# A change to a kernel

A Trainium2 kernel in raw Bass. Each change is traced through the code before it is run; then its result is given, and at the end why.

## The inputs

From the reference program:

~~~python
kernel_name = 'mk_conv_preact_d1_conv_nchw128_r2_c775bd'
_drawn_inputs = setup_inputs
def setup_inputs(seed: int=0):
    np.random.seed(seed)
    _w = jnp.asarray
    def _rec_inputs():
        import jax
        import jax.numpy as jnp
        _gk = jax.random.key(seed)
        x = -0.0002091 + 1 * jax.random.normal(jax.random.fold_in(_gk, 1), (32, 64, 56, 56), jnp.float32)
        return x
    x = _rec_inputs()
    def _L0_conv_setup():
        import jax, jax.numpy as jnp
        import numpy as np
        from jax import lax
        BN_EPS = 1e-05
        W_BITS = 8
        def quantize_weight(w, bits):
            qmax = 2.0 ** (bits - 1) - 1.0
            scale = jnp.max(jnp.abs(w)) / qmax
            wq = jnp.round(w / scale) * scale
            return w + lax.stop_gradient(wq - w)
        def conv3x3(x, w, b):
            y = lax.conv_general_dilated(x, w, window_strides=(1, 1), padding=((1, 1), (1, 1)), dimension_numbers=('NCHW', 'OIHW', 'NCHW'))
            return y + b[None, :, None, None]
        def batchnorm(x, gamma, beta):
            mu = jnp.mean(x, axis=(0, 2, 3), keepdims=True)
            var = jnp.var(x, axis=(0, 2, 3), keepdims=True)
            xhat = (x - mu) * lax.rsqrt(var + BN_EPS)
            return gamma[None, :, None, None] * xhat + beta[None, :, None, None]
        key = jax.random.key(seed)
        ks = jax.random.split(key, 5)
        N, C, H, W = (32, 64, 56, 56)
        x = jax.random.normal(ks[0], (N, C, H, W), dtype=jnp.float32)
        w1 = jax.random.normal(ks[1], (C, C, 3, 3), dtype=jnp.float32) * 0.05
        b1 = jax.random.normal(ks[2], (C,), dtype=jnp.float32) * 0.01
        w2 = jax.random.normal(ks[3], (C, C, 3, 3), dtype=jnp.float32) * 0.05
        b2 = jax.random.normal(ks[4], (C,), dtype=jnp.float32) * 0.01
        return {'x': x, 'w1': w1, 'b1': b1, 'gamma1': jnp.ones((C,), jnp.float32), 'beta1': jnp.zeros((C,), jnp.float32), 'w2': w2, 'b2': b2, 'gamma2': jnp.ones((C,), jnp.float32), 'beta2': jnp.zeros((C,), jnp.float32)}
    _L0_conv_all = _L0_conv_setup()
    _L0_conv_in = {k: v for k, v in _L0_conv_all.items() if k in ('w1', 'b1', 'gamma1', 'beta1', 'w2', 'b2', 'gamma2', 'beta2')}
    del _L0_conv_all
    return {'x': x, 'L0_conv_w1': _L0_conv_in['w1'], 'L0_conv_b1': _L0_conv_in['b1'], 'L0_conv_gamma1': _L0_conv_in['gamma1'], 'L0_conv_beta1': _L0_conv_in['beta1'], 'L0_conv_w2': _L0_conv_in['w2'], 'L0_conv_b2': _L0_conv_in['b2'], 'L0_conv_gamma2': _L0_conv_in['gamma2'], 'L0_conv_beta2': _L0_conv_in['beta2']}
def setup_inputs(seed=0):
    import zlib
    import numpy as np
    out = dict(_drawn_inputs(seed))
    spreads = {'L0_conv_gamma1': (1.0, 0.2),
     'L0_conv_beta1': (0.0, 0.1),
     'L0_conv_gamma2': (1.0, 0.2),
     'L0_conv_beta2': (0.0, 0.1)}
    factors = {}
    for name, (base, spread) in spreads.items():
        noise = np.random.default_rng([zlib.crc32(name.encode()), seed]).standard_normal(out[name].shape)
        drawn = base * np.exp(spread * noise) if base else spread * noise
        out[name] = jnp.asarray(drawn.astype(out[name].dtype))
    for name, factor in factors.items():
        out[name] = (out[name] * factor).astype(out[name].dtype)
    return out
~~~

## The kernel

This version passes the check below. Parts that the changes do not touch are left out, as marked.

~~~python
from contextlib import ExitStack
import concourse.bass as bass
from concourse import mybir
F32 = mybir.dt.float32
F16 = mybir.dt.float16
BF16 = mybir.dt.bfloat16
U32 = mybir.dt.uint32
ALU = mybir.AluOpType
ACT = mybir.ActivationFunctionType
AX = mybir.AxisListType
P = 128
GN_EPS = 1e-5
# ... lines 13 to 16 left out
GN_GAIN = GN_SCALE * 2.0 ** 0.5
BN_SCALE = 64.0
def conv_block_kernel(nc, x, w1, b1, g1, be1, w2, b2, g2, be2, out):
    NIMG, C, H, W = x.shape
    assert C == 64 and H == 56 and W == 56 and NIMG == 32
# ... lines 22 to 29 stand in the diff
    NT = C * 9
    RES = 13
    SPILL = NP - RES
    LEAD = 2
    NJ = 2
    NPC = 5
    BUF = (0, 1, 2, 1)
    GN_CHUNK = 8 * W
    NGN = PIX // GN_CHUNK
    PAIR2 = [*range(SPILL, NP), *range(SPILL)]
    SLOT2 = [t + SPILL if t < RES - SPILL else t - (RES - SPILL) for t in range(NP)]
    PAIR3 = [*PAIR2[SPILL:2 * SPILL], PAIR2[NP - 1], *PAIR2[2 * SPILL:NP - 1], *PAIR2[:SPILL]]
    SLOT3 = [*SLOT2[SPILL:2 * SPILL], None, *SLOT2[2 * SPILL:NP - 1], *SLOT2[SPILL:2 * SPILL]]
# ... lines 43 to 49 stand in the diff
    ACT_MADE = [*((t, j) for t in range(3) for j in range(1, 4)), (4, None)]
    SUMMED = [(4, 0), (4, 2), (4, 3)] + [(t, q) for t in range(5, 13) for q in (1, 0, 2, 3)] + [(13, 0), (13, 2), (14, 0), (14, 2), (15, 0)]
    BN_PLAN = {4: [(0, 0)], 5: [(0, 1), (0, 2)], 6: [(0, 3), (1, 0)], 7: [(1, 1), (1, 2)], 8: [(1, 3), (2, 0)],
               9: [(2, 1), (2, 2)], 10: [(2, 3), (3, 0)], 11: [(3, 1), (3, 2)], 12: [(3, 3)],
               14: [(4, 1), (13, 1), (13, 3), (14, 1)], 15: [(14, 3), (15, 1), (15, 2), (15, 3)]}
    BN_ORDER = [[r for t in sorted(BN_PLAN) for r in BN_PLAN[t]], [(t, q) for t in range(NP) for q in range(NQ)]]
    BN_GROUPS = ((16, 23, 24), (16, 32, 48, 60, 63, 64))
    assert sorted([*SUMMED, *BN_ORDER[0]]) == BN_ORDER[1]
    SPILL_AT = (6, 8, 10)
    LOAD_BEHIND = {0: (5,), 1: (6,), 2: (7, 8), 3: (9, 10), 4: (11,), 5: (12,)}
    with ExitStack() as ctx:
        def sb(name, shape, dt):
            return ctx.enter_context(nc.sbuf_tensor(name, shape, dt))
        def psum(name, shape, dt):
# ... lines 64 to 79 stand in the diff
        identf = part(C)[0:C]
        identb = part(C // 2).bitcast(BF16)[0:C]
        wabsb = part(P)[0:C]
        par_rows = part(P)[0:32]
        ones = part(P)
        idx = part(32)
        idxt = part(32)
        eye = part(32)
        neg_half = part(1)
# ... lines 89 to 97 stand in the diff
        wstat = sb("wstat", [P, 4], F32)
        qscale = sb("qscale", [P, 2], F32)
        evac_scale = sb("evac_scale", [P, 2], F32)
        pow2 = sb("pow2", [P, 2], F32)
        pabs = sb("pabs", [P, 2], F32)
        warm = sb("warm", [P, 1], F32)
        gn_tup = sb("gn_tup", [P, 2, NGN, 6], F32)
        gn_mv = sb("gn_mv", [P, 2, 2], F32)
        gn_swap = sb("gn_swap", [P, 2, 2], F32)
        gn_sum = sb("gn_sum", [P, 2, 2], F32)
        gn_tmp = sb("gn_tmp", [P, 2, 6], F32)
        gn_sd = sb("gn_sd", [P, 1], F32)
        gn_s_all = sb("gn_s_all", [P, NP], F32)
        gn_b_all = sb("gn_b_all", [P, NP], F32)
        skip_s = sb("skip_s", [P, NP], F32)
        skip_b = sb("skip_b", [P, NP], F32)
        bn_tup = sb("bn_tup", [P, 4 * 2 * NQ, 6], F32)
        bn_mv = sb("bn_mv", [P, 2], F32)
        bn_acc = [sb(f"bn_acc{n}", [P, 2], F32) for n in (1, 2)]
        bn_w = sb("bn_w", [P, 2, 12], F32)
        bn_affine = sb("bn_affine", [P, 2, 2], F32)
        bn_sd = sb("bn_sd", [P, 2], F32)
        conv_ps = psum("conv_ps", [P, 3, 2, 512], F32)
        stat_ps = psum("stat_ps", [P, 512], F32)
        wt_ps = psum("wt_ps", [P, 2 * 512], BF16)
# ... lines 123 to 138 left out
        wmat_ready = sem("wmat_ready")
# ... lines 140 to 151 left out
        act_ready = sem("act_ready")
        direct_act = [sem(f"direct_act{n}") for n in (1, 2)]
        hi_ready = [sem(f"hi_ready{n}") for n in (1, 2)]
        lo_ready = [sem(f"lo_ready{n}") for n in (1, 2)]
        round_done = [sem(f"round_done{n}") for n in (1, 2)]
        evacuated = [sem(f"evacuated{n}") for n in (1, 2)]
# ... lines 158 to 161 left out
        bn_step = [sem(f"bn_step{n}") for n in (1, 2)]
        bn_sums = [sem(f"bn_sums{n}") for n in (1, 2)]
        bn_combined = [sem(f"bn_combined{n}") for n in (1, 2)]
        bn_chain = [sem(f"bn_chain{n}") for n in (1, 2)]
# ... lines 166 to 172 stand in the diff
        y2_loaded = [sem(f"y2_loaded{n}") for n in range(SPILL)]
        skip_coef = sem("skip_coef")
        x3_loaded = [sem(f"x3_loaded{b}") for b in range(4)]
        u_ready = sem("u_ready")
        sum_ready = sem("sum_ready")
        last_affine = sem("last_affine")
        out_ready = sem("out_ready")
        first_stored = [sem(f"first_stored{n}") for n in range(SPILL + 1)]
        out_stored = sem("out_stored")
        A1, B1, A2 = bn_w[:, 0, 8:9], bn_w[:, 0, 9:10], bn_w[:, 1, 8:9]
# ... lines 183 to 198 stand in the diff
            return split[:, t % 2, 0]
        def lo_of(t):
# ... lines 201 to 210 stand in the diff
        params_ps = stat_ps[:, C:C + 6]
        combined_ps = stat_ps[:, CH + 8:CH + 10]
        def bank_of(ph, t, q, a):
            if (ph, t, q) == (1, NP - 1, NQ - 1):
                return (stat_ps[:, :], wt_ps[:, :].bitcast(F32))[a]
            return conv_ps[:, BUF[q], a]
# ... lines 217 to 232 stand in the diff
            for n in range(NGN):
                cols = slice(n * GN_CHUNK, (n + 1) * GN_CHUNK)
                sp.dma_start(slots[:, 0, cols], pair_view(x, 0)[:, cols]).then_inc(x0_loaded[n], 16)
            def load_in_quarters(t):
                n = PIX // 4
                for k in range(4):
                    sp.dma_start(slots[:, t, k * n:(k + 1) * n], pair_view(x, t)[:, k * n:(k + 1) * n]).then_inc(x_loaded[t], 16)
            for t in range(1, 4):
                load_in_quarters(t)
# ... lines 242 to 254 stand in the diff
                    load_in_quarters(later)
                if t in SPILL_AT:
                    n = SPILL_AT.index(t)
                    sp.wait_ge(bn_seen[0], BN_ORDER[0].index((n, NQ - 1)) + 1)
                    sp.dma_start(y1_spill[n], slots[:, n]).then_inc(y1_spilled[n], 16)
                if t - 1 in SPILL_AT:
                    n = SPILL_AT.index(t - 1)
                    sp.wait_ge(y1_spilled[n], 16)
                    sp.dma_start(slots[:, n, 0:PIX], pair_view(x, RES + n)).then_inc(x_loaded[RES + n], 16)
            for t in range(SPILL):
                sp.wait_ge(evacuated[1], NQ * (t + 1))
                sp.dma_start(y2_spill[t], slots[:, SLOT2[t], 0:PIX]).then_inc(y2_spilled[t], 16)
            for t in range(SPILL):
                sp.wait_ge(evacuated[1], NQ * (t + SPILL + 1))
                sp.wait_ge(bn_seen[1], NQ * (t + 1))
                sp.wait_ge(y2_spilled[t], 16)
                sp.dma_start(slots[:, SLOT2[NP - SPILL + t]], y1_spill[t]).then_inc(y1_loaded[t], 16)
            sp.wait_ge(evacuated[1], NQ * (2 * SPILL + 1))
            sp.wait_ge(lo_ready[1], NQ)
            sp.dma_start(x3_buffers[3], pair_view(x, PAIR3[3])).then_inc(x3_loaded[3], 16)
            sp.wait_ge(lo_ready[1], NQ * NP)
            sp.dma_start(x3_buffers[0], pair_view(x, PAIR3[0])).then_inc(x3_loaded[0], 16)
            sp.wait_ge(round_done[1], NQ * (NP - 1))
            sp.dma_start(x3_buffers[1], pair_view(x, PAIR3[1])).then_inc(x3_loaded[1], 16)
            sp.wait_ge(round_done[1], NQ * NP)
            sp.dma_start(x3_buffers[2], pair_view(x, PAIR3[2])).then_inc(x3_loaded[2], 16)
            for u in range(NP):
                dst = pair_view(out, PAIR3[u])
# ... lines 283 to 295 stand in the diff
            def evacuation_scale(n):
                pool.wait_ge(qscale_ready, n + 1)
                nc.gpsimd.tensor_scalar(evac_scale[:, n:n + 1], qscale[:, n:n + 1],
                                        1.0 / (GN_SCALE, BN_SCALE)[n], None, ALU.mult).then_inc(evac_scale_ready, 1)
# ... lines 300 to 303 left out
            nc.gpsimd.memset(wmat[1][:, :, :], 0.0).then_inc(consts_set, 1)
# ... lines 305 to 311 left out
            for a in range(4):
                rows = slice(32 * a, 32 * a + 32)
                for h in range(2):
                    cols = slice(C * h + 32 * (a % 2), C * h + 32 * (a % 2) + 32)
                    nc.gpsimd.tensor_scalar(bn_avg[rows, cols], eye[rows, :], 0.5 / (NP * NQ), None,
                                            ALU.mult).then_inc(averages_made, 1)
                    pool.wait_ge(averages_made, 2 * a + h + 1)
            STEPS = 7
            for t in range(NJ, NP):
                m = t % 2
                base = STEPS * (t - NJ)
                tmp = lambda c: gn_tmp[:, m, c:c + 1]
                pool.wait_ge(gn_swapped, t + 1)
                nc.gpsimd.tensor_tensor(tmp(0), gn_mv[:, m, 0:1], gn_swap[:, m, 0:1], ALU.subtract).then_inc(gn_pool, 1)
                nc.gpsimd.tensor_tensor(gn_sum[:, m, :], gn_mv[:, m, :], gn_swap[:, m, :], ALU.add).then_inc(gn_pool, 1)
                pool.wait_ge(gn_pool, base + 1)
                nc.gpsimd.tensor_scalar(tmp(1), tmp(0), tmp(0), 0.5, ALU.mult, ALU.mult).then_inc(gn_pool, 1)
                pool.wait_ge(gn_pool, base + 3)
                nc.gpsimd.tensor_scalar(tmp(2), gn_sum[:, m, 1:2], tmp(1), 2 * GN_EPS, ALU.add, ALU.add).then_inc(gn_pool, 1)
                pool.wait_ge(gn_pool, base + 4)
                nc.gpsimd.tensor_tensor(tmp(3), tmp(2), neg_half, ALU.pow).then_inc(gn_pool, 1)
                pool.wait_ge(gn_pool, base + 5)
                nc.gpsimd.tensor_scalar(tmp(4), tmp(3), tmp(3), tmp(2), ALU.mult, ALU.mult).then_inc(gn_pool, 1)
                pool.wait_ge(gn_pool, base + 6)
                nc.gpsimd.tensor_scalar(tmp(5), tmp(4), -0.5 * GN_GAIN, 1.5 * GN_GAIN, ALU.mult, ALU.add).then_inc(gn_pool, 1)
                pool.wait_ge(gn_pool, base + 7)
                nc.gpsimd.tensor_tensor(gn_s_all[:, t:t + 1], tmp(5), tmp(3), ALU.mult).then_inc(gn_scale_ready, 1)
                pool.wait_ge(gn_scale_ready, t - NJ + 1)
                nc.gpsimd.tensor_scalar(gn_b_all[:, t:t + 1], gn_s_all[:, t:t + 1], gn_sum[:, m, 0:1], -0.5, ALU.mult,
                                        ALU.mult).then_inc(gn_coef_ready, 1)
            evacuation_scale(1)
        @block.scalar
        def _(sc):
            sc.dma_start(wraw[0], w1.rearrange("o i a b -> o (i a b)")).then_inc(weights_loaded[0], 16)
            for r, v in enumerate((b1, g1, be1, b2, g2, be2)):
                sc.dma_start(par_rows[r:r + 1].rearrange("r (h c) -> r h c", h=2),
                             v.rearrange("(r c) -> r c", r=1).unsqueeze(1).to_broadcast([1, 2, C])).then_inc(params_loaded, 16)
            sc.dma_start(wraw[1], w2.rearrange("o i a b -> o (i a b)")).then_inc(weights_loaded[1], 16)
# ... lines 350 to 352 left out
                return ACT.Relu, B1, A1
            def wait_source(ph, t):
                if ph == 0:
                    sc.wait_ge(gn_coef_ready, t + 1)
# ... lines 357 to 384 stand in the diff
                if ph == 1 and q == 0 and t < 2:
                    if t == 0:
                        sc.wait_ge(hi_ready[1], NQ)
# ... lines 388 to 395 stand in the diff
                    total = ysums[:, 0, n:n + 1]
                if (ph, t, q) == (0, NP - 1, NQ - 1):
                    nc.scalar.activation(dst[:, 1], src[:, 1], ACT.Identity, bias=bias, scale=scale).then_inc(half_taken, 1)
                    sc.wait_ge(half_seen, 1)
                    dst, src = dst[:, 0], src[:, 0]
                nc.scalar.activation(dst, src, ACT.Identity, bias=bias, scale=scale, accum_out=total).then_inc(evacuated[ph], 1)
            def sum_squares(t, q):
                if (t, q) in SUMMED:
                    n = SUMMED.index((t, q))
                    if n >= 2:
                        sc.wait_ge(squared, n - 1)
                    nc.scalar.activation(squares[n % 2], conv_ps[:, BUF[q], :, 0:CH], ACT.Square, bias=par[:, 0:1],
                                         scale=evac_scale[:, 0:1], accum_out=ysums[:, 1, n:n + 1]).then_inc(squared, 1)
            def weight_round(n):
                sc.wait_ge(inverse_ready, n + 1)
                nc.scalar.activation(wraw[n], wraw[n], ACT.Identity, bias=pos_round,
                                     scale=wstat[0:C, n + 2:n + 3]).then_inc(rounded, 1)
            def weight_quantise(n, first, stop):
                if first == 0:
                    sc.wait_ge(rounded, n + 1)
                nc.scalar.activation(wq[n][:, first:stop], wraw[n].rearrange("o (i t) -> o t i", t=9)[:, first:stop], ACT.Identity,
                                     bias=neg_round).then_inc(quantised, 1)
            def gn_sqrt(t):
                sc.wait_ge(gn_var_ready, t + 1)
                nc.scalar.activation(gn_sd[:, :], gn_tmp[:, t % 2, 2:3], ACT.Sqrt).then_inc(gn_sd_ready, 1)
            sc.wait_ge(consts_set, 7)
# ... lines 422 to 427 left out
            sc.wait_ge(params_spread, 1)
            nc.scalar.copy(par[:, :], params_ps).then_inc(params_ready, 1)
            hi_and_act(0, 1)
            hi_and_act(0, 2)
            sc.wait_ge(params_ready, 1)
            sc.wait_ge(evac_scale_ready, 1)
# ... lines 434 to 483 left out
            def bn_sqrt(ph):
                sc.wait_ge(bn_var_ready[ph], 1)
                nc.scalar.activation(bn_sd[:, ph:ph + 1], bn_w[:, ph, 3:4], ACT.Sqrt, scale=-1.0).then_inc(bn_sd_ready[ph], 1)
            bn_sqrt(0)
            sc.wait_ge(bn_coef_ready[0], 1)
            sc.wait_ge(evac_scale_ready, 2)
# ... lines 490 to 502 left out
                    for q in range(3):
                        evacuate(1, t, q)
            bn_sqrt(1)
            sc.wait_ge(skip_coef, 3)
# ... lines 507 to 513 stand in the diff
                if u >= NP - SPILL:
                    sc.wait_ge(y2_loaded[u - (NP - SPILL)], 16)
                bias, scale = skip_b[:, PAIR3[u]:PAIR3[u] + 1], A2
                if u == IN_PSUM:
                    sc.wait_ge(last_affine, 1)
                    bias, scale = bn_w[:, 1, 11:12], bn_w[:, 1, 10:11]
                for k in range(PARTS[u]):
                    y = sums_of(u, k)
                    nc.scalar.activation(y, y, ACT.Identity, bias=bias, scale=scale).then_inc(u_ready, 1)
        @block.vector
        def _(dve):
            def chain(semaphore):
                n = 0
                def step(ins):
                    nonlocal n
                    n += 1
                    ins.then_inc(semaphore, 1)
# ... lines 531 to 534 left out
            def make_identities():
                setup_step(nc.vector.memset(idx[:, 0:1], 0.0))
                for n in (1, 2, 4, 8, 16):
                    setup_step(nc.vector.tensor_scalar(idx[:, n:2 * n], idx[:, 0:n], float(n), None, ALU.add))
# ... lines 539 to 543 left out
                setup_step(nc.vector.tensor_copy(identf[32:C, 32:C], eye[32:C]))
                nc.vector.tensor_copy(identb, identf).then_inc(ident_made, 1)
            def weight_absmax(n):
                dve.wait_ge(weights_loaded[n], 16)
                setup_step(nc.vector.tensor_reduce(wabs[0:C, n:n + 1], wraw[n], AX.X, ALU.max, apply_absolute_value=True))
                dve.wait_ge(consts_set, 7)
                nc.vector.tensor_scalar(wabsb, ones[0:C, :], wabs[0:C, n:n + 1], None, ALU.mult).then_inc(absmax_ready, 1)
            def weight_scale(n):
                dve.wait_ge(absmax_spread, n + 1)
                setup_step(nc.vector.tensor_reduce(wstat[:, n:n + 1], spread_ps, AX.X, ALU.max))
                nc.vector.tensor_scalar(qscale[:, n:n + 1], wstat[:, n:n + 1], 1.0 / QMAX, None, ALU.mult).then_inc(qscale_ready, 1)
                dve.wait_ge(qscale_ready, n + 1)
                nc.vector.reciprocal(wstat[:, n + 2:n + 3], qscale[:, n:n + 1]).then_inc(inverse_ready, 1)
            def power_of_two():
                dve.wait_ge(params_ready, 1)
                setup_step(nc.vector.tensor_reduce(pabs[:, 0:1], par[:, 1:3], AX.X, ALU.add, apply_absolute_value=True))
                setup_step(nc.vector.tensor_scalar(pabs[:, 1:2].bitcast(U32), pabs[:, 0:1].bitcast(U32), 0x7F800000, None,
                                                   ALU.bitwise_and))
                setup_step(nc.vector.tensor_scalar(pow2[:, 0:1], pabs[:, 1:2], 2.0 ** -60, None, ALU.max))
                setup_step(nc.vector.reciprocal(pabs[:, 0:1], pow2[:, 0:1]))
                setup_step(nc.vector.tensor_scalar(pow2[:, 1:2], pabs[:, 0:1], BN_SCALE, None, ALU.mult))
                setup_step(nc.vector.tensor_scalar(bn_affine[:, 0, 0:1], par[:, 1:2], 0.5, pow2[:, 1:2], ALU.mult, ALU.mult))
                setup_step(nc.vector.tensor_scalar(bn_affine[:, 0, 1:2], par[:, 2:3], pow2[:, 1:2], None, ALU.mult))
                setup_step(nc.vector.tensor_scalar(bn_affine[:, 1, 0:1], par[:, 4:5], 0.5, None, ALU.mult))
                setup_step(nc.vector.tensor_copy(bn_affine[:, 1, 1:2], par[:, 5:6]))
            def conv1_matrix():
                dve.wait_ge(transposed, 1)
# ... lines 571 to 578 stand in the diff
                    if t >= 1:
                        dve.wait_ge(x_loaded[t], 64 if t < RES else 16)
                    if t >= 2:
                        dve.wait_ge(gn_aggregated, t - 1)
                for n in range(first, stop):
                    if t == 0:
                        dve.wait_ge(x0_loaded[n], 16)
                    ins = nc.vector.bn_stats(gn_tup[:, m, n, :], slots[:, t % RES, n * GN_CHUNK:(n + 1) * GN_CHUNK])
                if stop == NGN:
                    ins.then_inc(gn_tuples, 1)
# ... lines 589 to 596 left out
            def gn_variance(t):
# ... lines 598 to 600 left out
                nc.vector.tensor_tensor(gn_sum[:, m, :], gn_mv[:, m, :], gn_swap[:, m, :], ALU.add)
                gn_step(nc.vector.tensor_tensor(tmp(0), gn_mv[:, m, 0:1], gn_swap[:, m, 0:1], ALU.subtract))
                gn_step(nc.vector.tensor_scalar(tmp(1), tmp(0), tmp(0), 0.5, ALU.mult, ALU.mult))
                nc.vector.tensor_scalar(tmp(2), gn_sum[:, m, 1:2], tmp(1), 2 * GN_EPS, ALU.add, ALU.add).then_inc(gn_var_ready, 1)
            def gn_coefficients(t):
# ... lines 606 to 609 left out
                gn_step(nc.vector.tensor_scalar(tmp(4), tmp(3), tmp(3), tmp(2), ALU.mult, ALU.mult))
                gn_step(nc.vector.tensor_scalar(tmp(5), tmp(4), -0.5 * GN_GAIN, 1.5 * GN_GAIN, ALU.mult, ALU.add))
                gn_step(nc.vector.tensor_tensor(gn_s_all[:, t:t + 1], tmp(5), tmp(3), ALU.mult))
                nc.vector.tensor_scalar(gn_b_all[:, t:t + 1], gn_s_all[:, t:t + 1], gn_sum[:, m, 0:1], -0.5, ALU.mult,
                                        ALU.mult).then_inc(gn_coef_ready, 1)
            acted = [0, 0]
            def apart(ph, t, j):
# ... lines 617 to 648 stand in the diff
                lo(ph, t, j)
            bn_steps = [chain(s) for s in bn_step]
            taken = [0, 0]
            def bn_stats(ph, *rounds):
                for t, q in rounds:
                    n = taken[ph]
                    assert BN_ORDER[ph][n] == (t, q)
                    g = sum(n >= stop for stop in BN_GROUPS[ph])
                    first = BN_GROUPS[ph][g - 1] if g else 0
                    if n == first and g:
                        dve.wait_ge(bn_sums[ph], g)
                    last = (ph, t, q) == (0, NP - 1, NQ - 1)
                    raw = last or (ph, t) == (1, NP - 1)
                    if raw:
                        dve.wait_ge(round_done[ph], NQ * t + q + 1)
                        dve.wait_ge(evac_scale_ready, ph + 1)
                        rows = [bank_of(ph, t, q, s)[:, 0:CH] for s in range(2)]
                    else:
                        dve.wait_ge(evacuated[ph], NQ * t + q + 1)
                        rows = [round_rows(slot_of(ph, t), ph, q)[:, s] for s in range(2)]
                    for s in range(2):
                        if last and s == 1:
                            ins.then_inc(half_seen, 1)
                            dve.wait_ge(half_taken, 1)
                        ins = nc.vector.bn_stats(bn_tup[:, 2 * (n - first) + s, :], rows[s])
                    ins.then_inc(bn_seen[ph], 1)
                    taken[ph] += 1
                    if n + 1 == BN_GROUPS[ph][g]:
                        bn_accumulate(ph, first, n + 1, raw)
            def bn_accumulate(ph, first, stop, raw):
# ... lines 679 to 681 left out
                step(nc.vector.bn_aggr(bn_mv[:, :], bn_tup[:, 0:2 * (stop - first), :].rearrange("p a b -> p (a b)")))
                if raw:
                    scale = evac_scale[:, ph:ph + 1]
                    nc.vector.tensor_scalar(mean, mean, scale, par[:, 3 * ph:3 * ph + 1], ALU.mult, ALU.add)
                    step(nc.vector.tensor_scalar(second, second, scale, scale, ALU.mult, ALU.mult))
                ins = nc.vector.scalar_tensor_tensor(out=second, in0=mean, scalar=mean, in1=second, op0=ALU.mult, op1=ALU.add)
                if stop == BN_GROUPS[ph][-1]:
                    ins.then_inc(bn_sums[ph], 1)
                    return
                step(ins)
                nc.vector.scalar_tensor_tensor(out=bn_acc[ph][:, :], in0=bn_mv[:, :], scalar=float(stop - first),
                                               in1=bn_acc[ph][:, :], op0=ALU.mult, op1=ALU.add).then_inc(bn_sums[ph], 1)
                dve.wait_ge(bn_sums[ph], BN_GROUPS[ph].index(stop) + 1)
            def bn_add_summed():
                step = bn_steps[0]
                dve.wait_ge(evacuated[0], NQ * (NP - 1) + 1)
                dve.wait_ge(squared, len(SUMMED))
                step(nc.vector.tensor_reduce(ytotal, ysums, AX.X, ALU.add))
                step(nc.vector.scalar_tensor_tensor(out=bn_acc[0][:, :], in0=ytotal, scalar=0.5 / CH, in1=bn_acc[0][:, :],
                                                    op0=ALU.mult, op1=ALU.add))
            def bn_coefficients(ph):
# ... lines 703 to 708 left out
                step(nc.vector.scalar_tensor_tensor(out=v(2), in0=mean, scalar=mean, in1=v(1), op0=ALU.mult, op1=ALU.subtract))
                nc.vector.tensor_scalar(neg_var, v(2), 0.0, BN_EPS, ALU.min, ALU.subtract).then_inc(bn_var_ready[ph], 1)
                step(nc.vector.tensor_scalar(neg_mean, mean, -1.0, None, ALU.mult))
                dve.wait_ge(bn_sd_ready[ph], 1)
                step(nc.vector.reciprocal(root, bn_sd[:, ph:ph + 1]))
                nc.vector.tensor_tensor(v(7), root, half_gamma, ALU.mult)
                step(nc.vector.scalar_tensor_tensor(out=v(6), in0=root, scalar=root, in1=neg_var, op0=ALU.mult, op1=ALU.mult))
                step(nc.vector.scalar_tensor_tensor(out=v(8), in0=v(6), scalar=3.0, in1=v(7), op0=ALU.add, op1=ALU.mult))
                shift = nc.vector.scalar_tensor_tensor(out=v(9), in0=v(8), scalar=neg_mean, in1=beta, op0=ALU.mult, op1=ALU.add)
                if ph == 0:
                    shift.then_inc(bn_coef_ready[0], 1)
                else:
                    nc.vector.tensor_scalar(v(10), v(8), evac_scale[:, 1:2], None, ALU.mult)
                    step(shift)
                    nc.vector.tensor_scalar(skip_b[:, :], gn_b_all[:, :], v(9), None, ALU.add).then_inc(skip_coef, 1)
                    dve.wait_ge(skip_coef, 3)
                    i = PAIR3[IN_PSUM]
                    nc.vector.tensor_scalar(v(11), v(8), par[:, 3:4], skip_b[:, i:i + 1], ALU.mult, ALU.add).then_inc(last_affine, 1)
            def skip_coefficients():
                nc.vector.tensor_scalar(skip_s[:, :], gn_s_all[:, :], 1.0 / GN_SCALE, None, ALU.mult).then_inc(skip_coef, 1)
                nc.vector.tensor_scalar(gn_b_all[:, :], gn_b_all[:, :], 1.0 / GN_SCALE, None, ALU.mult).then_inc(skip_coef, 1)
# ... lines 730 to 830 left out
            for u in range(NP):
                i = PAIR3[u]
                dve.wait_ge(x3_loaded[u % 4], XCOUNT[u])
                for k in range(PARTS[u]):
                    xs, y = part_of(x3_buffers[u % 4], u, k), sums_of(u, k)
                    dst = xs if u == IN_PSUM else y
                    dve.wait_ge(u_ready, FIRST[u] + k + 1)
                    nc.vector.scalar_tensor_tensor(out=y, in0=xs, scalar=skip_s[:, i:i + 1], in1=y, op0=ALU.mult,
                                                   op1=ALU.add).then_inc(sum_ready, 1)
                    dve.wait_ge(sum_ready, FIRST[u] + k + 1)
                    nc.vector.scalar_tensor_tensor(out=dst, in0=y, scalar=0.0, in1=xs, op0=ALU.max, op1=ALU.add).then_inc(out_ready, 1)
        @block.tensor
        def _(pe):
            def keep_warm(n, count):
                for _ in range(count):
                    nc.tensor.matmul(conv_ps[:, 0, 0, 0:CH], wmat[n][:, 0:2, :].rearrange("p t o -> p (t o)"),
                                     wmat[n][:, :, :].rearrange("p t o -> p (t o)")[:, 0:CH], start=True, stop=True)
# ... lines 848 to 850 left out
            def weight_transposes(n):
                for tap in range(9):
                    if tap in (0, 5):
                        pe.wait_ge(quantised, 2 * n + (1 if tap == 0 else 2))
                    for h in range(2):
# ... lines 856 to 881 stand in the diff
                    if q == 3 and (ph, t) == (1, NP - 1):
                        pe.wait_ge(bn_combined[0], 1)
                    elif q == 3:
                        pe.wait_ge(evacuated[ph], t * NQ + 2)
                    elif t >= 1:
                        pe.wait_ge(evacuated[ph], t * NQ + (-3, 0, -1)[q])
                    earlier = (t, 1) if q == 3 else (t - 1, (0, 3, 2)[q])
                    if ph == 0 and earlier in SUMMED:
                        pe.wait_ge(squared, SUMMED.index(earlier) + 1)
                    for part, ready in ((hi_all, hi_ready), (lo_all, lo_ready)):
                        if pieced:
# ... lines 893 to 902 stand in the diff
            pe.wait_ge(ident_made, 1)
            pe.wait_ge(consts_set, 7)
            spread_absmax(0)
            keep_warm(1, 10)
# ... lines 907 to 911 left out
            pe.wait_ge(wmat_ready, 1)
# ... lines 913 to 928 left out
            pe.wait_ge(evacuated[0], NQ * NP - 3)
            pe.wait_ge(squared, len(SUMMED))
            pe.wait_ge(wmat_ready, 2)
# ... lines 932 to 934 left out
            pe.wait_ge(evacuated[0], NQ * NP)
# ... lines 936 to 942 left out
def kernel(**inputs):
# ... lines 944 to 949 left out
    for name in _INS:
        a = _np.ascontiguousarray(inputs[name])
        arrays[f"in_{name}_dram"] = a
        args.append(nc.dram_tensor(f"in_{name}_dram", a.shape, _mybir.dt.from_np(a.dtype), kind="ExternalInput").ap())
# ... lines 954 to 958 left out
~~~

## The check

Each version is built for the chip and then run in the instruction-level simulator with its race detector on. The run must end, and the outputs must be finite and agree with the reference within bounds. A version can fail by a data race, a semaphore race, a deadlock, NaN or inf, wrong values, a read of memory that it has not written, or a refusal by the build. The simulator fills memory that was never written with NaN and refuses most reads of bytes that still belong to an earlier tile. The race detector takes semaphore waits and drains, with what follows from them, as order. Queue order serves between TensorE's matmuls and transposes, except in the row-tile case below; on another engine it does not order a compute instruction's write after an earlier compute instruction's read, whatever the distance. It also counts as data races, when nothing orders them, two engines on one PSUM bank and 32-partition quadrant, reads included; two matmuls from different row tiles of one tiling mode into one bank and quadrant; and two Pool instructions in which different Q7 cores both read or both write the same 16 partitions, the cores being counted from each operand's start partition. A wait on an engine's compute instruction covers its earlier compute instructions. Most reads of SBUF or PSUM bytes last written under another tensor's name are refused, padding included.

## Change 1, to the kernel above

~~~diff
--- before.py
+++ after.py
@@ -22,8 +22,6 @@
     NP = NIMG // 2
     PIX = H * W
     J = H // 2
-    KB = J + 1
-    AREA = 2 * KB * W
     RB = 7
     CH = RB * W
     NQ = J // RB
@@ -43,7 +41,7 @@
     FREE = SLOT2[NP - 1]
     IN_PSUM = SPILL
     CUTS = [[0, CH, 2 * CH, 4 * CH, 6 * CH, PIX], [0, 4 * CH, PIX]] + [[0, PIX]] * (NP - 2)
-    PARTS = [NQ + 1 if u == IN_PSUM else len(CUTS[u]) - 1 for u in range(NP)]
+    PARTS = [2 * NQ if u == IN_PSUM else len(CUTS[u]) - 1 for u in range(NP)]
     FIRST = [sum(PARTS[:u]) for u in range(NP + 1)]
     XPARTS = [PARTS[u - 4] if 4 <= u < 6 else 1 for u in range(NP)]
     XCOUNT = [16 * sum(XPARTS[u % 4:u + 1:4]) for u in range(NP)]
@@ -64,16 +62,16 @@
             return ctx.enter_context(nc.psum_tensor(name, shape, dt))
         def sem(name):
             return ctx.enter_context(nc.semaphore(name))
-        y1_spill = nc.dram_tensor("y1_spill", [SPILL, P, AREA], F32, kind="Internal").ap()
+        y1_spill = nc.dram_tensor("y1_spill", [SPILL, P, PIX], F32, kind="Internal").ap()
         y2_spill = nc.dram_tensor("y2_spill", [SPILL, P, PIX], F32, kind="Internal").ap()
-        slots = sb("slots", [P, RES, AREA], F32)
-        split = sb("split", [P, 2, 2, AREA], F16)
-        xa = sb("xa", [P, AREA], F32)
+        slots = sb("slots", [P, RES, PIX], F32)
+        split = sb("split", [P, 2, 2, PIX], F16)
+        xa = sb("xa", [P, PIX], F32)
         used = 0
         def part(n):
             nonlocal used
             used += n
-            assert used <= AREA
+            assert used <= PIX
             return xa[:, used - n:used]
         wraw = [part(NT)[0:C], part(NT)[0:C]]
         wq = [part(NT // 2).bitcast(BF16)[0:C].rearrange("o (t i) -> o t i", t=9) for _ in range(2)]
@@ -89,9 +87,9 @@
         pos_round = part(1)[0:C]
         ysums = part(2 * len(SUMMED)).rearrange("p (k n) -> p k n", k=2)
         ytotal = part(2)
-        squares = [part(CH).bitcast(BF16).rearrange("p (s m) -> p s m", s=2) for _ in range(2)]
         neg_round = part(1)[0:C]
-        wmat = [sb(f"wmat{n}", [P, 9, C], BF16) for n in (1, 2)]
+        wmat = [sb("wmat1", [P, 9, C], BF16), sb("wmat2", [P, 12, C], BF16)]
+        squares = [sb(f"squares{n}", [P, 2, CH], BF16)[:, :, :] for n in range(2)]
         bn_avg = sb("bn_avg", [P, P], F32)
         par = sb("par", [P, 6], F32)
         wabs = sb("wabs", [P, 2], F32)
@@ -166,7 +164,6 @@
         bn_var_ready = [sem(f"bn_var_ready{n}") for n in (1, 2)]
         bn_sd_ready = [sem(f"bn_sd_ready{n}") for n in (1, 2)]
         bn_coef_ready = [sem(f"bn_coef_ready{n}") for n in (1, 2)]
-        halo_done = sem("halo_done")
         y1_spilled = [sem(f"y1_spilled{n}") for n in range(SPILL)]
         y1_loaded = [sem(f"y1_loaded{n}") for n in range(SPILL)]
         y2_spilled = [sem(f"y2_spilled{n}") for n in range(SPILL)]
@@ -183,16 +180,11 @@
         def pair_view(t, i):
             return t[2 * i:2 * i + 2].rearrange("n c h w -> (n c) (h w)")
         def piece(ap, ph, j):
-            flat = lambda a: a.rearrange("p s r w -> p s (r w)")
             if ph == 0:
-                v = ap[:, 0:2 * (J - 1) * W].rearrange("p (s r w) -> p s r w", s=2, w=W)
-                first, stop = ((0, 10), (10, 17), (17, 24), (24, J - 1))[j]
-                return [flat(v[:, :, first:stop])] + ([ap[:, 2 * (J - 1) * W:PIX]] if j == 3 else [])
-            v = ap.rearrange("p (s r w) -> p s r w", s=2, w=W)
-            first, stop = ((0, 9), (9, 16), (16, 23), (23, KB))[j]
-            return [flat(v[:, :, first:stop])]
-        def whole(ap, ph):
-            return ap[:, 0:PIX] if ph == 0 else ap
+                first, stop = ((0, 15), (15, 29), (29, 43), (43, H))[j]
+                return ap[:, first * W:stop * W]
+            first, stop = ((0, 8), (8, 15), (15, 22), (22, J))[j]
+            return ap.rearrange("p (s m) -> p s m", s=2)[:, :, first * W:stop * W]
         def slot_of(ph, t):
             return slots[:, (t % RES) if ph == 0 else SLOT2[t]]
         def hi_of(t):
@@ -201,10 +193,12 @@
             return split[:, t % 2, 1]
         def round_rows(slot, ph, q):
             if ph == 0:
-                v = slot.rearrange("p (s m) -> p s m", s=2)[:, :, W:]
-            else:
-                v = slot[:, 0:PIX].rearrange("p (s m) -> p s m", s=2)
-            return v[:, :, q * CH:(q + 1) * CH]
+                return slot.rearrange("p (s m) -> p s m", s=2)[:, :, q * CH:(q + 1) * CH]
+            return slot[:, 2 * q * CH:2 * (q + 1) * CH].rearrange("p (s m) -> p s m", s=2)
+        def by_parity(ap):
+            return ap.rearrange("p (r s w) -> p s r w", s=2, w=W)
+        def bank_rows(ap):
+            return ap.rearrange("p s (r w) -> p s r w", w=W)
         x3_buffers = [slots[:, FREE, 0:PIX], *(
             split[:, k].rearrange("p h a -> p (h a)").bitcast(F32)[:, 0:PIX] for k in range(2)), xa[:, 0:PIX]]
         spread_ps = stat_ps[:, 0:C]
@@ -217,16 +211,11 @@
         def part_of(ap, u, k):
             if u != IN_PSUM:
                 return ap[:, CUTS[u][k]:CUTS[u][k + 1]]
-            halves = ap.rearrange("p (s m) -> p s m", s=2)
-            if k < NQ - 1:
-                return halves[:, :, k * CH:(k + 1) * CH]
-            return halves[:, k - (NQ - 1), (NQ - 1) * CH:NQ * CH]
+            return by_parity(ap[:, 2 * (k // 2) * CH:2 * (k // 2 + 1) * CH])[:, k % 2]
         def sums_of(u, k):
             if u != IN_PSUM:
                 return part_of(slots[:, SLOT3[u], 0:PIX], u, k)
-            if k < NQ - 1:
-                return conv_ps[:, BUF[k], :, 0:CH]
-            return bank_of(1, NP - 1, NQ - 1, k - (NQ - 1))[:, 0:CH]
+            return bank_of(1, NP - 1, k // 2, k % 2)[:, 0:CH].rearrange("p (r w) -> p r w", w=W)
         block = ctx.enter_context(nc.Block())
         @block.sync
         def _(sp):
@@ -242,13 +231,7 @@
             sp.wait_ge(round_done[0], 1)
             load_in_quarters(4)
             for t in range(NP):
-                s = t % RES
-                v = slots[:, s].rearrange("p (s r w) -> p s r w", s=2, w=W)
                 sp.wait_ge(evacuated[0], NQ * (t + 1))
-                if t >= 1:
-                    sp.wait_ge(halo_done, 32 * t)
-                sp.dma_start(v[C:P, :, 0, :], v[0:C, :, J, :]).then_inc(halo_done, 16)
-                sp.dma_start(v[0:C, :, 0, :], v[C:P, :, 1, :]).then_inc(halo_done, 16)
                 for later in LOAD_BEHIND.get(t, ()):
                     if later == RES - 1:
                         sp.wait_ge(lo_ready[0], NQ + 1)
@@ -283,13 +266,19 @@
                 src = x3_buffers[3] if u == IN_PSUM else slots[:, SLOT3[u], 0:PIX]
                 for k in range(PARTS[u]):
                     sp.wait_ge(out_ready, FIRST[u] + k + 1)
-                    sp.dma_start(part_of(dst, u, k), part_of(src, u, k)).then_inc(first_stored[u] if u <= SPILL else out_stored, 16)
+                    if u == IN_PSUM:
+                        if k % 2:
+                            cols = slice((k - 1) * CH, (k + 1) * CH)
+                            sp.dma_start(dst[:, cols], src[:, cols]).then_inc(first_stored[u], 16)
+                    else:
+                        sp.dma_start(part_of(dst, u, k), part_of(src, u, k)).then_inc(first_stored[u] if u < SPILL else out_stored, 16)
                     if u < 2:
                         sp.dma_start(part_of(x3_buffers[u], u, k), part_of(pair_view(x, PAIR3[u + 4]), u, k)).then_inc(x3_loaded[u], 16)
                 if 1 <= u <= SPILL:
                     n = u - 1
                     sp.wait_ge(first_stored[n], 16 * PARTS[n])
                     sp.dma_start(slots[:, SLOT3[n], 0:PIX], y2_spill[n]).then_inc(y2_loaded[n], 16)
+            sp.wait_ge(first_stored[IN_PSUM], 16 * NQ)
             sp.wait_ge(out_stored, 16 * (NP - 1 - SPILL))
         @block.gpsimd
         def _(pool):
@@ -357,28 +346,26 @@
                 elif t >= NP - SPILL:
                     sc.wait_ge(y1_loaded[t - (NP - SPILL)], 16)
                 else:
-                    sc.wait_ge(halo_done, 32 * (PAIR2[t] + 1))
+                    sc.wait_ge(evacuated[0], NQ * (PAIR2[t] + 1))
             def hi_whole(ph, t):
                 func, bias, scale = affine(ph, t)
                 wait_source(ph, t)
-                nc.scalar.activation(whole(hi_of(t), ph), whole(slot_of(ph, t), ph), func, bias=bias,
+                nc.scalar.activation(hi_of(t), slot_of(ph, t), func, bias=bias,
                                      scale=scale).then_inc(hi_ready[ph], NQ)
             def hi_piece(ph, t, j):
                 func, bias, scale = affine(ph, t)
                 if j == 0:
                     wait_source(ph, t)
-                for h, a in zip(piece(hi_of(t), ph, j), piece(slot_of(ph, t), ph, j)):
-                    ins = nc.scalar.activation(h, a, func, bias=bias, scale=scale)
-                ins.then_inc(hi_ready[ph], 1)
+                nc.scalar.activation(piece(hi_of(t), ph, j), piece(slot_of(ph, t), ph, j), func, bias=bias,
+                                     scale=scale).then_inc(hi_ready[ph], 1)
             def hi_and_act(t, j):
                 hi_piece(0, t, j)
                 func, bias, scale = affine(0, t)
-                for a in piece(slot_of(0, t), 0, j):
-                    ins = nc.scalar.activation(a, a, func, bias=bias, scale=scale)
-                ins.then_inc(act_ready, 1)
+                a = piece(slot_of(0, t), 0, j)
+                nc.scalar.activation(a, a, func, bias=bias, scale=scale).then_inc(act_ready, 1)
             def act_whole(t):
                 func, bias, scale = affine(0, t)
-                a = whole(slot_of(0, t), 0)
+                a = slot_of(0, t)
                 nc.scalar.activation(a, a, func, bias=bias, scale=scale).then_inc(act_ready, 1)
             def evacuate(ph, t, q):
                 sc.wait_ge(round_done[ph], NQ * t + q + 1)
@@ -388,8 +375,10 @@
                         sc.wait_ge(direct_act[1], NQ)
                     else:
                         sc.wait_ge(lo_ready[1], 2 * NQ)
-                dst = round_rows(slot_of(ph, t), ph, q)
-                src, bias, scale = conv_ps[:, BUF[q], :, 0:CH], par[:, 3 * ph:3 * ph + 1], evac_scale[:, ph:ph + 1]
+                dst, src = round_rows(slot_of(ph, t), ph, q), conv_ps[:, BUF[q], :, 0:CH]
+                if ph == 1:
+                    dst, src = by_parity(slot_of(1, t)[:, 2 * q * CH:2 * (q + 1) * CH]), bank_rows(src)
+                bias, scale = par[:, 3 * ph:3 * ph + 1], evac_scale[:, ph:ph + 1]
                 total = None
                 if ph == 0 and (t, q) in SUMMED:
                     n = SUMMED.index((t, q))
@@ -507,7 +496,7 @@
             for u in range(NP):
                 if u >= 6:
                     if u - 4 == IN_PSUM:
-                        sc.wait_ge(first_stored[IN_PSUM], 16 * PARTS[IN_PSUM])
+                        sc.wait_ge(first_stored[IN_PSUM], 16 * NQ)
                     else:
                         sc.wait_ge(out_ready, FIRST[u - 3])
                     sc.dma_start(x3_buffers[u % 4], pair_view(x, PAIR3[u])).then_inc(x3_loaded[u % 4], 16)
@@ -571,8 +560,10 @@
                 nc.vector.tensor_copy(wmat[0][:, :, :].rearrange("p t o -> p (t o)"), wt_ps[:, 0:NT]).then_inc(wmat_ready, 1)
             def conv2_matrix():
                 dve.wait_ge(transposed, 2)
-                nc.vector.tensor_scalar(wmat[1][:, :, :].rearrange("p t o -> p (t o)"), wt_ps[:, 0:NT], pow2[:, 0:1], None,
-                                        ALU.mult).then_inc(wmat_ready, 1)
+                for half, first in ((slice(0, C), 3), (slice(C, P), 0)):
+                    ins = nc.vector.tensor_scalar(wmat[1][half, first:first + 9, :].rearrange("p t o -> p (t o)"), wt_ps[half, 0:NT],
+                                                  pow2[half, 0:1], None, ALU.mult)
+                ins.then_inc(wmat_ready, 1)
             def gn_stats(t, first=0, stop=NGN):
                 m = t % 2
                 if first == 0:
@@ -617,32 +608,31 @@
                 return (t < 2 and j == 0) if ph == 0 else t == 0
             def area_of(ph, t, j):
                 if apart(ph, t, j):
-                    return slots[:, RES - 1] if ph == 0 else xa
+                    return slots[:, RES - 1] if ph == 0 else xa[:, :]
                 return slot_of(ph, t)
             def act(ph, t, j=None):
                 scale, bias = (gn_s_all[:, t:t + 1], gn_b_all[:, t:t + 1]) if ph == 0 else (A1, B1)
-                views = lambda ap: [whole(ap, ph)] if j is None else piece(ap, ph, j)
+                view = lambda ap: ap if j is None else piece(ap, ph, j)
                 if not apart(ph, t, j):
                     dve.wait_ge(hi_ready[ph], NQ * t + (NQ if j is None else j + 1))
                 elif ph == 0:
                     dve.wait_ge(gn_coef_ready, t + 1)
-                for a, s in zip(views(area_of(ph, t, j)), views(slot_of(ph, t))):
-                    ins = nc.vector.tensor_scalar(a, s, scale, bias, ALU.mult, ALU.add)
-                ins.then_inc(direct_act[ph], 1)
+                nc.vector.tensor_scalar(view(area_of(ph, t, j)), view(slot_of(ph, t)), scale, bias, ALU.mult,
+                                        ALU.add).then_inc(direct_act[ph], 1)
                 acted[ph] += 1
             def lo(ph, t, j=None):
-                views = lambda ap: [whole(ap, ph)] if j is None else piece(ap, ph, j)
+                view = lambda ap: ap if j is None else piece(ap, ph, j)
                 dve.wait_ge(hi_ready[ph], NQ * t + (NQ if j is None else j + 1))
                 made = (t, j) if (t, j) in ACT_MADE else (t, None)
                 if ph == 0 and made in ACT_MADE:
                     dve.wait_ge(act_ready, ACT_MADE.index(made) + 1)
                 else:
                     dve.wait_ge(direct_act[ph], acted[ph])
-                for a, h, l in zip(views(area_of(ph, t, j)), views(hi_of(t)), views(lo_of(t))):
-                    if ph == 0:
-                        ins = nc.vector.tensor_tensor(l, a, h, ALU.subtract)
-                    else:
-                        ins = nc.vector.scalar_tensor_tensor(out=l, in0=a, scalar=0.0, in1=h, op0=ALU.max, op1=ALU.subtract)
+                a, h, l = view(area_of(ph, t, j)), view(hi_of(t)), view(lo_of(t))
+                if ph == 0:
+                    ins = nc.vector.tensor_tensor(l, a, h, ALU.subtract)
+                else:
+                    ins = nc.vector.scalar_tensor_tensor(out=l, in0=a, scalar=0.0, in1=h, op0=ALU.max, op1=ALU.subtract)
                 ins.then_inc(lo_ready[ph], NQ if j is None else 1)
             def act_and_lo(ph, t, j=None):
                 act(ph, t, j)
@@ -856,26 +846,40 @@
                         mm = nc.tensor.transpose(wt_ps[C * h:C * h + C, tap * C:tap * C + C], wq[n][:, tap, :], identb)
                 mm.then_inc(transposed, 1)
             TAPS = ((1, 1), (1, 0), (1, 2), (0, 1), (0, 0), (0, 2), (2, 1), (2, 0), (2, 2))
-            def one_tile(ph, t, n, part, q, a, b, last):
+            def one_tile(t, n, part, q, a, b, last):
                 ky, kx = TAPS[n]
-                src = part[C * a:C * a + C, t % 2]
-                bank = bank_of(ph, t, q, a)[C * b:C * b + C, 0:CH].rearrange("p (r w) -> p r w", w=W)
+                rows = part[C * a:C * a + C, t % 2].rearrange("p (r w) -> p r w", w=W)
+                bank = conv_ps[C * b:C * b + C, BUF[q], a, 0:CH].rearrange("p (r w) -> p r w", w=W)
                 w0, w1 = max(0, 1 - kx), min(W, W + 1 - kx)
-                lhs = wmat[ph][C * a:C * a + C, ky * 3 + kx, :]
-                half = b if ph == 0 else a
-                r0 = 1 if half == 0 and q == 0 and ky == 0 else 0
-                r1 = RB - 1 if half == 1 and q == NQ - 1 and ky == 2 else RB
+                r0 = 1 if b == 0 and q == 0 and ky == 0 else 0
+                r1 = RB - 1 if b == 1 and q == NQ - 1 and ky == 2 else RB
+                top = 2 * RB * q + b + ky - 1
+                return nc.tensor.matmul(bank[:, r0:r1, w0:w1], wmat[0][C * a:C * a + C, ky * 3 + kx, :],
+                                        rows[:, top + 2 * r0:top + 2 * r1 - 1:2, w0 + kx - 1:w1 + kx - 1],
+                                        start=n == 0 and part is hi_all, stop=last)
+            def parity_tile(t, kx, taps, part, q, e, b, first, last):
+                first_row, base, rows_of = ((0, 6, slice(0, P)), (0, 3, slice(0, P)), (-1, 0, slice(C, P)), (1, 9, slice(0, C)))[2 * taps + e]
+                rows = part[rows_of, t % 2].rearrange("p (s r w) -> p s r w", s=2, w=W)[:, b]
+                bank = bank_of(1, t, q, e)[C * b:C * b + C, 0:CH].rearrange("p (r w) -> p r w", w=W)
+                w0, w1 = max(0, 1 - kx), min(W, W + 1 - kx)
+                top = RB * q + first_row
+                r0, r1 = max(0, -top), min(RB, J - top)
+                return nc.tensor.matmul(bank[:, r0:r1, w0:w1], wmat[1][rows_of, base + kx, :],
+                                        rows[:, top + r0:top + r1, w0 + kx - 1:w1 + kx - 1], start=first, stop=last)
+            def taps_of_part(ph, t, q, part):
                 if ph == 0:
-                    rows = src[:, 0:PIX].rearrange("p (r w) -> p r w", w=W)
-                    top = J * b + RB * q + ky - 1
-                else:
-                    rows = src.rearrange("p (s r w) -> p s r w", s=2, w=W)[:, b]
-                    top = RB * q + ky
-                    if half == 0 and q == NQ - 1 and ky == 2:
-                        nc.tensor.matmul(bank[:, RB - 1, w0:w1], lhs, rows[:, 0, w0 + kx - 1:w1 + kx - 1], start=False, stop=False)
-                        r1 = RB - 1
-                return nc.tensor.matmul(bank[:, r0:r1, w0:w1], lhs, rows[:, top + r0:top + r1, w0 + kx - 1:w1 + kx - 1],
-                                        start=n == 0 and part is hi_all, stop=last)
+                    for n in range(9):
+                        for a in range(2):
+                            for b in range(2):
+                                mm = one_tile(t, n, part, q, a, b, n == 8 and part is lo_all)
+                    return mm
+                for kx in (1, 0, 2):
+                    for taps in range(2):
+                        for e in range(2):
+                            for b in range(2):
+                                mm = parity_tile(t, kx, taps, part, q, e, b, part is hi_all and kx == 1 and taps == 0,
+                                                 part is lo_all and kx == 2 and taps == 1)
+                return mm
             hi_all, lo_all = split[:, :, 0], split[:, :, 1]
             def conv(ph, t, pieced=False, after=None):
                 for q in range(NQ):
@@ -893,10 +897,7 @@
                             pe.wait_ge(ready[ph], NQ * t + q + 1)
                         elif q == 0:
                             pe.wait_ge(ready[ph], t * NQ + NQ)
-                        for n in range(9):
-                            for a in range(2):
-                                for b in range(2):
-                                    mm = one_tile(ph, t, n, part, q, a, b, n == 8 and part is lo_all)
+                        mm = taps_of_part(ph, t, q, part)
                     mm.then_inc(round_done[ph], 1)
                     if after and q in after:
                         after[q]()
~~~

### Trace

1. Hunks in order.
   - `KB` and `AREA` go. `PARTS[IN_PSUM]` becomes 2·NQ = 8.
   - `slots`, `split`, `xa` and `y1_spill` shrink from 3248 to 3136 columns.
   - `squares` leaves `xa` for its own tensors. `wmat2` becomes [P,12,C].
   - `halo_done` and its two DMAs per tile go.
   - `piece`, `round_rows`, `part_of` and `sums_of` are re-indexed; `by_parity` and `bank_rows` are new.
   - Stores for `u == IN_PSUM` are paired, so the `first_stored` and `out_stored` waits change.
   - `wait_source` uses `evacuated[0]` instead of the halo.
   - `hi_*`, `act*` and `lo` become single instructions. `evacuate` writes by parity in phase 1.
   - `conv2_matrix` becomes two writes. `one_tile` becomes conv1 only, and `parity_tile` is new.

2. Space and operands. P = 128, NP = 16, PIX = 3136, J = 28, RB = 7, CH = 392, NQ = 4. `slots` loses 13·112·4 = 5824 B; `squares` adds 3136 B and `wmat2` adds 384 B, so the total falls. `xa` loses 784 columns of parts against a limit 112 lower, so its assert holds. `x3_buffers[1]` needs 2·3136 fp16 = 3136 fp32, exactly what `split[:, k]` holds.

3. conv1 indices. `top = 2 * RB * q + b + ky - 1`. For q=0, b=0, ky=0: top = -1, r0 = 1, rows 1:12:2, six rows against bank rows 1:7. For q=3, b=1, ky=2: top = 44, r1 = 6, rows 44:55:2, six rows. For q=1, b=0, ky=1: top = 14, rows 14:27:2, seven rows. Output half b holds rows of parity b and bank a holds image a. Row tile a writes only bank a, so no two row tiles share a bank here.

4. conv2 weights. The lower half holds tap k at index 3+k and the upper half at k. For e=0, base 6 gives lower ky=1 and upper ky=2 at row index i; base 0 on the upper half gives ky=0 at i-1. For e=1, base 3 gives lower ky=0 and upper ky=1; base 9 on the lower half gives ky=2 at i+1. These are the three needed rows. The edges work: q=0 with -1 gives r0 = 1, and q=3 with +1 gives top = 22, r1 = 6.

5. PSUM flags of conv2. `first` is true for hi, kx=1, taps=0, once for each (e, b), and that matmul covers all 392 columns. The Trainium skill's PSUM page has such a flag clear the bank only on the quadrants written, so b=0 and b=1 stay independent. In the 64-row mode, bank e=0 takes only row tile 64 and bank e=1 only row tile 0; the 128-row matmuls are another mode. No row-tile conflict appears within that mode.

6. `conv2_matrix`. Does anything read unwritten columns of `wmat[1]`? `nc.gpsimd.memset(wmat[1][:, :, :], 0.0)` covers all twelve, and `weight_absmax` has DVE wait `consts_set` ≥ 7 first. The increment sits on the second write, and a wait on it covers the first.

7. The tail. For u=3, k=0..7 pairs bank `k // 2, k % 2` with seven rows of x, both [P,7,56]. Each part has its own PSUM bank, so ACT at k+1 and DVE at k do not meet. One tensor input is in PSUM. Stores at k = 1, 3, 5, 7 write 784 columns each, giving 64 on `first_stored[3]`, which ACT and the SP tail await as 16·NQ. `out_stored` gets u = 4..15, 12 stores, against 16·(16-1-3) = 192. The counts agree.

8. Removed halo. Its waits were the SP wait `32 * t` and `wait_source`; both are gone or replaced. The spill waits `bn_seen[0]`, which follows all four evacuations of that tile. Nothing is left waiting on `halo_done`.

9. Phase 1 in-place evacuation. Round 0 writes columns 0:784, which are image 0 rows 0..13, beyond piece 0 (rows 0..7). Does a later piece still read them? For t=0 and t=1 the printed branch waits, with `direct_act[1]` ≥ NQ or `lo_ready[1]` ≥ 2·NQ. An unpieced conv already needs the whole tile's lo.

10. Phase 0 in-place evacuation: the same question. `round_rows` gives `slot.rearrange("p (s m) -> p s m", s=2)[:, :, q * CH:(q + 1) * CH]`. Round 0 writes columns 0:392 and 1568:1960, which are x rows 0..6 and 28..34. The new pieces are rows 0..14, 15..28, 29..42 and 43..55. So round 0 overwrites row 28 of piece 1 and rows 29..34 of piece 2. Round 1 writes rows 35..41 (piece 2), and round 2 writes rows 42..48, reaching piece 3 from row 43.

11. Who still reads those rows? `lo(0, t, j)` on DVE reads `area_of(0, t, j)`. For j ≥ 1, `apart` is false, so the source is slot t itself. For t = 0..2, `ACT_MADE` lists pieces 1..3 made in place, so lo(0, 0, 2) reads slot 0, rows 29..42, after `act_ready`.

12. What orders the ACT write after that read? `evacuate(0, 0, 0)` waits `round_done[0]` ≥ 1. A pieced PE round 0 waits only `ready[ph], NQ * t + q + 1`, hence hi_ready ≥ 1 and lo_ready ≥ 1: lo(0,0,0) alone. lo(0,0,2) raises lo_ready to 3. The extra waits in `evacuate` are under `if ph == 1`, so phase 0 has none. The same gap stands between round 2 and lo(0,0,3), and again for t=1, where round 0 needs lo_ready 5 while lo(0,1,2) makes it 7.

13. Did the old layout close this? Old round 0 wrote 56:448 and 1680:2072. Old piece 0 was 0:560 and 1512:2072, so the write ended exactly at the piece's edge. Old round 1 ended at 2464, and piece 1 ended at 1512 + 17·56 = 2464. The old pieces therefore kept every evacuation inside pieces already consumed by that round. The new sequential pieces lose this, while the destination still has one half starting at row 28.

14. Could another wait close it? The ACT and DVE schedules in lines 434 to 483 and 730 to 830 are left out. A `gn_coef_ready` wait from DVE might cover some of t=0's pieces if placed suitably; that cannot be established. For t=2 on, the coefficients come from Pool through `gn_swapped`, no visible carrier for lo(0,1,2) or lo(0,1,3). The printed waits give no path.

15. Weighing. Arithmetic, counts, space and phase 1 hold. The remaining fault is ACT writing rows of slot t while DVE `lo` may still be reading them in pieced conv1 tiles. If the overwrite came first, values would also be wrong, but the detector reports the missing order whichever access is earlier. The forecast is a data race in `slots`, met in the first conv1 tiles, with some doubt left by the unseen schedule.

Verdict before the run: it fails with a data race (chance of passing: 17 in 100).

### Result

The version failed with a data race.

~~~text
RaceCondition: Single-core race (core 0)
WRITE(slots) without proper synchronization with prior op READ(slots) which is DVE instruction #43, but this WRITE is only synchronized with DVE instructions through #39.
Prior Instruction I-1101 : DVE TensorTensor wait:S[act_ready]>=1 out=[dt.float16@split_set+3976:[[12544, 128], [1, 784]]] in=[dt.float32@slots_set+840:[[40768, 128], [1, 784]], dt.float16@split_set+840:[[12544, 128], [1, 784]]] op=AluOpType.subtract  update:S[lo_ready1]++1
Current Instruction I-533 : ACT Activation wait:S[round_done1]>=1 out=[dt.float32@slots_set:[[40768, 128], [1568, 2], [1, 392]]] in=[dt.float32@conv_ps_set:[[3072, 128], [512, 2], [1, 392]], dt.float32@par_set:[[6, 128], [1, 1]], dt.float32@evac_scale_set:[[2, 128], [1, 1]], 0] func=ActivationFunctionType.Identity  update:S[evacuated1]++1
~~~

## Trying a fix

Steps 10 and 12 found this. I-533 is `evacuate(0, 0, 0)` behind `round_done[0]` ≥ 1. I-1101 is `lo(0, 0, 1)`, DVE #43, reading `slots` columns 840:1624, which row 28 (1568:1624) ends. Row-interleaved y1 keeps each round inside consumed pieces, without extra waits.

~~~diff
--- before.py
+++ after.py
@@ -185,5 +185,5 @@
                 return ap[:, first * W:stop * W]
             first, stop = ((0, 8), (8, 15), (15, 22), (22, J))[j]
-            return ap.rearrange("p (s m) -> p s m", s=2)[:, :, first * W:stop * W]
+            return ap[:, 2 * first * W:2 * stop * W]
         def slot_of(ph, t):
             return slots[:, (t % RES) if ph == 0 else SLOT2[t]]
@@ -193,6 +193,4 @@
             return split[:, t % 2, 1]
         def round_rows(slot, ph, q):
-            if ph == 0:
-                return slot.rearrange("p (s m) -> p s m", s=2)[:, :, q * CH:(q + 1) * CH]
             return slot[:, 2 * q * CH:2 * (q + 1) * CH].rearrange("p (s m) -> p s m", s=2)
         def by_parity(ap):
@@ -376,7 +374,6 @@
                     else:
                         sc.wait_ge(lo_ready[1], 2 * NQ)
-                dst, src = round_rows(slot_of(ph, t), ph, q), conv_ps[:, BUF[q], :, 0:CH]
-                if ph == 1:
-                    dst, src = by_parity(slot_of(1, t)[:, 2 * q * CH:2 * (q + 1) * CH]), bank_rows(src)
+                dst = by_parity(slot_of(ph, t)[:, 2 * q * CH:2 * (q + 1) * CH])
+                src = bank_rows(conv_ps[:, BUF[q], :, 0:CH])
                 bias, scale = par[:, 3 * ph:3 * ph + 1], evac_scale[:, ph:ph + 1]
                 total = None
@@ -860,5 +857,5 @@
             def parity_tile(t, kx, taps, part, q, e, b, first, last):
                 first_row, base, rows_of = ((0, 6, slice(0, P)), (0, 3, slice(0, P)), (-1, 0, slice(C, P)), (1, 9, slice(0, C)))[2 * taps + e]
-                rows = part[rows_of, t % 2].rearrange("p (s r w) -> p s r w", s=2, w=W)[:, b]
+                rows = by_parity(part[rows_of, t % 2])[:, b]
                 bank = bank_of(1, t, q, e)[C * b:C * b + C, 0:CH].rearrange("p (r w) -> p r w", w=W)
                 w0, w1 = max(0, 1 - kx), min(W, W + 1 - kx)
~~~

Round q of conv1 now writes x rows 14q to 14q+13, and piece q ends at row 14q+14, so `round_done` covers every reader. Phase 1 pieces, `split` and `parity_tile` follow the same row-interleaved order, and the statistics only pool a whole block. Counts and space stay. The new risks are `accum_out` over three free dimensions and a left-out line that assumes the old order; a pass is more likely than not. Chance of passing: 77 in 100.

The patched version passed the check.

The try's "piece q ends at row 14q+14" holds for q = 0 to 2; piece 3 ends at row 55, which is also the last row that round 3 writes, so the conclusion stands. The run confirms the four edits together, none of them alone; `accum_out` over three free dimensions was accepted and no left-out line broke on the new order. It does not show the patched version on a chip, where it was not run. The patch cures the fault by moving the writes, adds no wait, and gives up only the two-half y1 layout.

## Why change 1 failed

The rule, from the check's text: an ACT write needs a path of semaphore waits or drains after an earlier DVE read of the same bytes. Before the change each phase 0 evacuation overlapped only pieces that the convolution had consumed by the end of that round, so `round_done` was enough.

The Trainium skill's architecture page says engines synchronize only through semaphores and calls unsynced access a real hazard. A chip could therefore subtract from overwritten data; the failing version was not run on one.

The trace in hindsight. The forecast was right. Steps 10 to 12 decided it. Three side remarks are false, and none bears on the verdict. Step 1 says the `out_stored` waits change, but that wait stands in the diff as an unchanged line; only the `first_stored` waits change. Step 12 says phase 0 has no extra wait in `evacuate`, but its last round, `(0, NP - 1, NQ - 1)`, waits `half_seen`; tile 0 has none. The worked pair was `lo(0, 0, 2)`, which also overlaps round 0, in rows 29 to 34; the message names the piece before it, whose row 28 step 10 had already listed.

Step 13 says the old pieces kept every evacuation inside them, but the last 112 columns of old round 3, 3136:3248, lay past every phase 0 piece, where no piece was read.

Steps 12 and 14 leaned on left-out schedules, including which convs are pieced. For tile 0, round 0, the message settles that no unseen wait orders the pair. For later rounds and tile 1 the gap stays likely; the patched version removes the overlap there too, whatever the schedule.

To carry over. When a change re-cuts the pieces of a buffer that a later stage overwrites in place, intersect each round's write columns with every piece, and check that the round's waits cover the last reader of each piece touched.
